# A change to a kernel

A Trainium2 kernel in Tile. Each change is traced through the code before it is run; then its result is given, and at the end why.

## The inputs

From the reference program:

~~~python
kernel_name = 'mk_perceiver_d2_seqx_r2_9aad09'
~~~

The reference program's inputs, by name, type and shape:

~~~text
x: float32 [16, 64, 512]
ctx_512: float32 [16, 1601, 256]
L0_xattn_Wq: float32 [512, 512]
L0_xattn_bq: float32 [512]
L0_xattn_Wk: float32 [256, 512]
L0_xattn_bk: float32 [512]
L0_xattn_Wv: float32 [256, 512]
L0_xattn_bv: float32 [512]
L0_xattn_Wo: float32 [512, 512]
L0_xattn_bo: float32 [512]
L0_attn_W_logA: float32 [16, 1, 32]
L0_attn_b_logA: float32 [16, 1]
L0_attn_W_XBC: float32 [16, 160, 32]
L0_attn_b_XBC: float32 [16, 160]
L0_attn_W_gate: float32 [16, 32, 32]
L0_attn_b_gate: float32 [16, 32]
L0_attn_W_out: float32 [512, 512]
L0_attn_b_out: float32 [512]
L0_ffn_router_w: float32 [16, 512]
L0_ffn_router_b: float32 [16]
L0_ffn_w1: float32 [2048, 512]
L0_ffn_b1: float32 [2048]
L0_ffn_w2: float32 [512, 2048]
L0_ffn_b2: float32 [512]
L1_xattn_Wq: float32 [512, 512]
L1_xattn_bq: float32 [512]
L1_xattn_Wk: float32 [256, 512]
L1_xattn_bk: float32 [512]
L1_xattn_Wv: float32 [256, 512]
L1_xattn_bv: float32 [512]
L1_attn_Wq: float32 [512, 64]
L1_attn_Wk: float32 [512, 64]
L1_attn_Wv: float32 [512, 512]
L1_ffn_w_gate: float32 [1536, 512]
L1_ffn_w_up: float32 [1536, 512]
L1_ffn_w_down: float32 [512, 1536]
~~~

## The kernel

This version passes the check below. Parts that the changes do not touch are left out, as marked.

~~~python
import math
from contextlib import ExitStack
import concourse.bass as bass
import concourse.tile as tile
from concourse import mybir
from concourse._compat import with_exitstack
from concourse.masks import make_identity
F32 = mybir.dt.float32
AF = mybir.ActivationFunctionType
ALU = mybir.AluOpType
AX = mybir.AxisListType
PSUM = bass.MemoryType.PSUM
P = 128
B, LQ, D = 16, 64, 512
NT = B * LQ
G = NT // P
LK, CD = 1601, 256
KC = (LK + P - 1) // P
KQ = ((0, 401), (401, 400), (801, 400), (1201, 400))
KB = ((0, 512), (512, 512), (1024, 512), (1536, 65))
NBLK, TOPK = 16, 4
FI = 1536
FC = FI // P
LN_EPS = 1e-5
NEG = -1.0e30
EARLY = 6
NORM0 = {18: (0,), 19: (1,), 20: (2,), 21: (3,), 30: (4, 5), 31: (6,)}
NPREP = 31
RND = 12582912.0
QMAX = 32767.0
C_BQ0, C_BK0, C_BB, C_BC, C_BG, C_B1, C_BQ1, C_BK1, NCOL = 0, 4, 8, 16, 24, 28, 44, 48, 52
R_BV0, R_BO0, R_BX, R_BOUT, R_B2, R_BV1, R_BA, R_RB, NROW = (
    0, 512, 1024, 1536, 2048, 2560, 3072, 3088, 3104)
def nkeys(c):
    return min(P, LK - c * P)
@with_exitstack
def perceiver_kernel(ctx: ExitStack, tc: tile.TileContext, x_d, ctxT_d, ctx_d, cols_d, rows_d,
# ... lines 38 to 41 left out
    def pool(stack, name, bufs=1, side="left", **kw):
        return stack.enter_context(
            tc.tile_pool(name=name, bufs=bufs, side=side, reuse_waits="tile", **kw))
    def mm(out, lhsT, rhs, start=True, stop=True):
        pe.matmul(out, lhsT=lhsT, rhs=rhs, start=start, stop=stop)
    turn = [0]
    def evac(out, in_):
        turn[0] += 1
        if turn[0] % 2:
            v.tensor_copy(out, in_)
        else:
            s.copy(out, in_)
    const = pool(ctx, "const")
    small = pool(ctx, "small", bufs=4)
    x = const.tile([P, G, D], F32, name="x", tag="x")
    cols = const.tile([P, NCOL], F32, name="cols", tag="cols")
    nc.sync.dma_start(out=cols, in_=cols_d)
    ident = const.tile([P, P], F32, name="ident", tag="ident")
    make_identity(nc, ident)
    eps = const.tile([P, 1], F32, name="eps", tag="eps")
    gp.memset(eps, LN_EPS)
    def col(at, n=1):
        return cols[:, at:at + n]
    early = ctx.enter_context(ExitStack())
    wpool = pool(early, "wpool", bufs=3, side="right")
    rpool = pool(early, "rpool", side="right")
    def load_w(name, src):
        n = src.shape[1]
        t = wpool.tile([P, n], F32, name=name, tag="w", padded_shape=[P, 2080])
        nc.sync.dma_start(out=t, in_=src)
        return t
    wkv0 = wpool.tile([P, 2048], F32, name="wkv0", tag="w", padded_shape=[P, 2080])
    nc.sync.dma_start(out=wkv0[:, :1024], in_=wkv0_d[:, :1024])
    rows = rpool.tile([P, NROW], F32, name="rows", tag="rows")
    def row(at, n=D):
        return rows[:, at:at + n]
    xnT = const.tile([P, 4, NT], F32, name="xnT", tag="xnT")
    lnp = pool(ctx, "lnp", bufs=2)
    st = const.tile([P, G, 6], F32, name="st", tag="st")
    mv = const.tile([P, G, 2], F32, name="mv", tag="mv")
    rstd = const.tile([P, G], F32, name="rstd", tag="rstd")
    def free(ins):
        return ins
    def ln_stats(g, pin=free):
        pin(v.bn_stats(st[:, g, :], x[:, g, :]))
        pin(v.bn_aggr(mv[:, g, :], st[:, g, :]))
    def ln_scale(g0, g1, pin=free):
        pin(s.activation(rstd[:, g0:g1], mv[:, g0:g1, 1], AF.Sqrt, bias=eps))
        pin(v.reciprocal(rstd[:, g0:g1], rstd[:, g0:g1]))
    def ln_norm(g, pin=free):
        xn = lnp.tile([P, D], F32, name="xn", tag="xn")
        pin(v.tensor_scalar(xn, x[:, g, :], mv[:, g, 0:1], rstd[:, g:g + 1],
                            ALU.subtract, ALU.mult))
        return xn
    def ln_transpose(g, xn, ps_pool, pin=free, dst=None, seen=None):
        ps = ps_pool.tile([P, 4, P], F32, name="ps", tag="mm")
        for c in range(4):
            pin(pe.transpose(ps[:, c, :], xn[:, c * P:(c + 1) * P], ident))
        dst = xnT if dst is None else dst
        pin(s.copy(dst[:, :, g * P:(g + 1) * P], ps))
        if seen is not None:
            seen(g, ps)
    def ln_out(g, ps_pool, **kw):
        ln_transpose(g, ln_norm(g), ps_pool, **kw)
    def add_rows(bias):
        for g in range(G):
            gp.tensor_tensor(x[:, g, :], x[:, g, :], bias, ALU.add)
    dram = pool(ctx, "dram", space=bass.MemoryType.DRAM)
    grid = [dram.tile([P, 512], F32, name=f"grid{n}", tag=f"grid{n}") for n in range(3 * FC)]
    pieces = ([wgate_d[f * P:(f + 1) * P, :] for f in range(FC)]
              + [wup_d[f * P:(f + 1) * P, :] for f in range(FC)]
              + [wdown_d[o * P:(o + 1) * P, k * 512:(k + 1) * 512]
                 for o in range(4) for k in range(3)])
    raw = {}
    def piece_load(n, prep):
        w = prep.tile([P, 16, 32], F32, name="w", tag="wraw")
        raw[n] = (w, prep.tile([P, 16], F32, name="wsc", tag="wsc"),
                  prep.tile([P, 16], F32, name="winv", tag="winv"))
        nc.sync.dma_start(out=w, in_=pieces[n].rearrange("p (b i) -> p b i", b=16))
    def piece_scale(n, pin=free):
        w, sc, inv = raw[n]
        pin(v.tensor_reduce(sc, w, AX.X, ALU.max, apply_absolute_value=True))
        pin(v.tensor_scalar(sc, sc, 1.0 / 7.0, 1e-12, ALU.mult, ALU.max))
        pin(v.reciprocal(inv, sc))
        pin(gp.tensor_tensor(w, w, inv.unsqueeze(2).to_broadcast([P, 16, 32]), ALU.mult))
    def piece_round(n, pin=free):
        w, sc, inv = raw.pop(n)
        pin(v.tensor_scalar(w, w, RND, RND, ALU.add, ALU.subtract))
        pin(gp.tensor_tensor(w, w, sc.unsqueeze(2).to_broadcast([P, 16, 32]), ALU.mult))
        nc.sync.dma_start(out=grid[n], in_=w.rearrange("p b i -> p (b i)"))
    with ExitStack() as st1:
        ctxp = pool(st1, "ctxp", bufs=2)
        qop = pool(st1, "qop")
        qo = xnT
        ctxT = {}
        def load_ctx(b):
            ctxT[b] = ctxp.tile([P, 2, LK], F32, name="ctxT", tag="ctxT")
            nc.sync.dma_start(out=ctxT[b], in_=ctxT_d[b].rearrange("(c p) k -> p c k", p=P))
        ones = qop.tile([P, P], F32, name="ones", tag="ones")
        gp.memset(ones, 1.0)
        ktp = pool(st1, "ktp", bufs=2)
        vp = pool(st1, "vp", bufs=2 * KC)
        ps_mm = pool(st1, "ps_mm", bufs=2, space=PSUM)
        pin = tc.keep_in_program_order
        def pmm(out, lhsT, rhs, start=True, stop=True):
            pin(pe.matmul(out, lhsT=lhsT, rhs=rhs, start=start, stop=stop))
        kts, vts, sts, rms, nms, accs, avs = {}, {}, {}, {}, {}, {}, {}
        def k_proj(u, i, z):
            b, c = u // 2, 2 * (u % 2) + i
            o, n = KQ[z]
            if z == 0:
                kts[u, i] = ktp.tile([P, LK], F32, name="kt", tag="kt")
            ps = ps_mm.tile([P, 512], F32, name="ps", tag="mm")
            for d in range(2):
                pmm(ps[:, :n], wkv0[:, 0, d, c * P:(c + 1) * P], ctxT[b][:, d, o:o + n],
                    d == 0, d == 1)
            pin(s.activation(kts[u, i][:, o:o + n], ps[:, :n], AF.Identity, bias=col(C_BK0 + c)))
        def v_proj(u, k):
            n = nkeys(k)
            b, e = u // 2, 256 * (u % 2)
            t = vts[u, k] = vp.tile([P, 256], F32, name="vt", tag="vt")
            ps = ps_mm.tile([P, 256], F32, name="ps", tag="mm")
            for i in range(2):
                pmm(ps[:n, :], ctxT[b][:, i, k * P:k * P + n], wkv0[:, 1, i, e:e + 256],
                    i == 0, i == 1)
            pin(v.tensor_tensor(t[:n, :], ps[:n, :], row(R_BV0 + e, 256)[:n, :], ALU.add))
        def flat(u):
            return sts[u]
        def by_head(t):
            return t.rearrange("p (r i j q) -> p r j i q", r=2, i=2, j=2)
        def scores(u, g):
            ks = range(4 * g, min(4 * g + 4, KC))
            m = nkeys(ks[-1])
            if g == 0:
                sts[u] = stp.tile([P, KC, 512], F32, name="st", tag="st")
            st = sts[u]
            sc = ps_sc.tile([P, 2, 4, 2 * P], F32, name="sc", tag="sc")
            for k in ks:
                for i in range(2):
                    for r in range(2):
                        rows_ = slice(64 * r, 64 * r + 64)
                        pmm(sc[:m, r, k - ks[0], i * P:(i + 1) * P],
                            kts[u, i][rows_, k * P:k * P + m], qds[u % 2][rows_, i, :])
            for r in range(2):
                pin(s.copy(st[:m, ks[0]:ks[-1] + 1, r * 256:(r + 1) * 256], sc[:m, r, 0:len(ks)]))
        def diagonal(u):
            b, c = u // 2, 2 * (u % 2)
            for j in range(4):
                r = slice(32 * j, 32 * j + 32)
                pin(gp.tensor_copy(qds[u % 2][r, :, (j % 2) * LQ:(j % 2 + 1) * LQ],
                                   qo[r, c:c + 2, b * LQ:(b + 1) * LQ]))
        def running_max(u, k):
            f = flat(u)
            if k == 2:
                rms[u] = mxp.tile([P, 2, 512], F32, name="rm", tag="rm")
                pin(v.tensor_tensor(rms[u], f[:, 0:2, :], f[:, 2:4, :], ALU.max))
            elif k + 1 < KC:
                pin(v.tensor_tensor(rms[u], rms[u], f[:, k:k + 2, :], ALU.max))
            else:
                m = nkeys(k)
                pin(v.tensor_tensor(rms[u][:m, 0], rms[u][:m, 0], f[:m, k, :], ALU.max))
        def maxima(u):
            ps = ps_mx.tile([P, 4, P], F32, name="mt", tag="mx")
            for j in range(4):
                pin(pe.transpose(ps[:, j, :], rms[u][:, 0, j * P:(j + 1) * P], ident))
            nms[u] = mxp.tile([P, 4], F32, name="nm", tag="nm", bufs=2)
            pin(v.tensor_reduce(nms[u], ps, AX.X, ALU.max, negate=True))
        def shift(u):
            nb = ps_mx.tile([P, 4, P], F32, name="nb", tag="mx")
            for j in range(4):
                pin(pe.transpose(nb[:, j, :], nms[u][:, j:j + 1].to_broadcast([P, P]), ident))
            nb = nb.rearrange("p j e -> p (j e)")
            f = flat(u)
            for k in range(0, KC, 2):
                n = min(2, KC - k)
                m = nkeys(k + n - 1)
                pin(v.tensor_tensor(f[:m, k:k + n, :], f[:m, k:k + n, :],
                                    nb[:m].unsqueeze(1).to_broadcast([m, n, 512]), ALU.add))
        def exps(u, k):
            n = min(2, KC - k)
            m = nkeys(k + n - 1)
            f = flat(u)
            pin(s.activation(f[:m, k:k + n, :], f[:m, k:k + n, :], AF.Exp))
            if u == 2 * B - 1:
                return
            if k == 2:
                accs[u] = mxp.tile([P, 2, 512], F32, name="acc", tag="acc")
                pin(gp.tensor_tensor(accs[u], f[:, 0:2, :], f[:, 2:4, :], ALU.add))
            elif 2 < k and n == 2:
                pin(gp.tensor_tensor(accs[u], accs[u], f[:, k:k + 2, :], ALU.add))
            elif n == 1:
                pin(gp.tensor_tensor(accs[u][:, 0], accs[u][:, 0], accs[u][:, 1], ALU.add))
                pin(gp.tensor_tensor(accs[u][:m, 0], accs[u][:m, 0], f[:m, k, :], ALU.add))
        def attend(u, i):
            st = sts[u]
            if i == 0:
                avs[u] = ps_av.tile([P, 2, 2, LQ], F32, name="av", tag="av")
            for k in range(KC):
                n = nkeys(k)
                for j in range(4):
                    e = (4 * i + j) * 32
                    pmm(avs[u][32 * j:32 * j + 32, 0, i, :], vts[u, k][:n, e:e + 32],
                        by_head(st[:n, k, :])[:, j // 2, j % 2, i, :], k == 0, k == KC - 1)
        def sum_up(u, parts):
            for z, (t, n) in enumerate(parts):
                for j in range(4):
                    pmm(avs[u][32 * j:32 * j + 32, 1, :, :], ones[:n, 0:32],
                        by_head(t[:n, :])[:, j // 2, j % 2, :, :], z == 0, z == len(parts) - 1)
        def divide(u):
            b, hf = u // 2, u % 2
            rs = mxp.tile([P, 2, LQ], F32, name="rs", tag="rs")
            pin(v.reciprocal(rs, avs[u][:, 1]))
            pin(v.tensor_tensor(qo[:, 2 * hf:2 * hf + 2, b * LQ:(b + 1) * LQ], avs[u][:, 0], rs,
                                ALU.mult))
        def project(g):
            po = ps_mm.tile([P, 512], F32, name="ps", tag="mm")
            for i in range(4):
                pmm(po, qo[:, i, g * P:(g + 1) * P], wo0[:, i, :], i == 0, i == 3)
            pin(v.tensor_tensor(x[:, g, :], x[:, g, :], po, ALU.add))
        U = 2 * B
        ctxT[0] = ctxp.tile([P, 2, LK], F32, name="ctxT", tag="ctxT")
        for z, (o, n) in enumerate(KQ):
            nc.sync.dma_start(out=ctxT[0][:, :, o:o + n], in_=ctxT_d[0, :, o:o + n].rearrange(
                "(c p) k -> p c k", p=P))
            if z == 0:
                for g in range(G):
                    nc.sync.dma_start(out=x[:, g, :], in_=x_d[g * P:(g + 1) * P, :])
        wq0 = load_w("wq0", wq0_d).rearrange("p (c e) -> p c e", c=4)
        nc.sync.dma_start(out=wkv0[:, 1024:], in_=wkv0_d[:, 1024:])
        nc.sync.dma_start(out=rows, in_=rows_d.partition_broadcast(P))
        wkv0 = wkv0.rearrange("p (k c e) -> p k c e", k=2, c=2)
        load_ctx(1)
        for z in range(4):
            for i in range(2):
                k_proj(0, i, z)
        with ExitStack() as stq:
            xtp = pool(stq, "xtp0")
            psq = pool(stq, "psq0", bufs=4, space=PSUM)
            xn0 = xtp.tile([P, 4, NT], F32, name="xn0", tag="xn0")
            for g in range(G):
                ln_stats(g)
            ln_scale(0, G)
            for g in range(G):
                ln_out(g, psq, dst=xn0)
            for h in range(2):
                for e in range(4):
                    ps = psq.tile([P, 512], F32, name="ps", tag="mm")
                    for c in range(4):
                        mm(ps, wq0[:, c, e * P:(e + 1) * P], xn0[:, c, h * 512:(h + 1) * 512],
                           c == 0, c == 3)
                    v.tensor_scalar(qo[:, e, h * 512:(h + 1) * 512], ps, col(C_BQ0 + e),
                                    1.0 / math.sqrt(32), ALU.add, ALU.mult)
        for k in range(EARLY):
            v_proj(0, k)
        wo0 = wpool.tile([P, 4, D], F32, name="wo0", tag="w", padded_shape=[P, 4, 520])
        for m in range(4):
            for r in range(2):
                j = 2 * (m % 2) + r
                nc.sync.dma_start(
                    out=wo0[32 * j:32 * j + 32, m // 2::2, :],
                    in_=wo0_d[32 * m:32 * m + 32].rearrange(
                        "p (g r e) -> p g r e", g=2, r=2)[:, :, r, :])
        stp = pool(st1, "stp", bufs=2)
        mxp = pool(st1, "mxp")
        prep = pool(st1, "prep1", bufs=2)
        qds = [mxp.tile([P, 2, P], F32, name="qd", tag=f"qd{i}") for i in range(2)]
        for t in qds:
            pin(gp.memset(t, 0.0))
        ps_sc = pool(st1, "ps_sc", space=PSUM)
        ps_av = pool(st1, "ps_av", space=PSUM)
        ps_mx = pool(st1, "ps_mx", space=PSUM)
        for u in range(U + 1):
            old, new = u >= 1, u < U
            k_at = iter(range(0, KC, 2))
            def next_exps(n):
                for _ in range(n if old else 0):
                    exps(u - 1, next(k_at))
            def next_k(i, z):
                if old and new:
                    k_proj(u, i, z)
            def next_v(*ks):
                for k in ks:
                    if old or k >= EARLY:
                        v_proj(u, k)
            if new:
                diagonal(u)
            if u < G:
                pin(gp.tensor_tensor(x[:, u, :], x[:, u, :], row(R_BO0), ALU.add))
            normed = [(g, ln_norm(g, pin)) for g in NORM0.get(u, ())]
            next_k(0, 0)
            if old:
                maxima(u - 1)
            next_k(0, 1)
            if old:
                shift(u - 1)
            next_k(0, 2)
            for g, xn in normed:
                ln_transpose(g, xn, ps_mm, pin)
            next_k(0, 3)
            for z in range(4):
                next_k(1, z)
                next_exps((1, 1, 0, 2)[z])
            if not new:
                next_exps(3)
                attend(u - 1, 0)
                attend(u - 1, 1)
                sum_up(u - 1, [(flat(u - 1)[:, k, :], nkeys(k)) for k in range(KC)])
                divide(u - 1)
                break
            if old and u <= NPREP:
                piece_round(u - 1, pin)
            if u < NPREP:
                piece_load(u, prep)
            next_v(0, 1)
            scores(u, 0)
            next_exps(2)
            next_v(2, 3)
            running_max(u, 2)
            next_v(4, 5)
            if u >= 2 and (u - 2) % 4 == 3:
                g = (u - 2) // 4
                project(g)
                ln_stats(g, pin)
                if g in (3, 6):
                    ln_scale(0 if g == 3 else 4, g + 1, pin)
            scores(u, 1)
            next_exps(1)
            next_v(6, 7)
            running_max(u, 4)
            next_v(8)
            running_max(u, 6)
            next_v(9)
            if u < NPREP:
                piece_scale(u, pin)
            if old:
                attend(u - 1, 0)
            scores(u, 2)
            next_v(10, 11)
            running_max(u, 8)
            next_v(12)
            running_max(u, 10)
            scores(u, 3)
            if u % 2 and u // 2 + 2 < B:
                load_ctx(u // 2 + 2)
            if old:
                attend(u - 1, 1)
                sum_up(u - 1, [(accs[u - 1][:, 0], P)])
            running_max(u, 12)
            pin(v.tensor_tensor(rms[u][:, 0], rms[u][:, 0], rms[u][:, 1], ALU.max))
            if old:
                divide(u - 1)
        project(G - 1)
        ln_stats(G - 1)
        ln_scale(G - 1, G)
        wm = load_w("wm", wm_d)
        wout = load_w("wout", wout_d).rearrange("p (c e) -> p c e", c=4)
    ffn0 = ctx.enter_context(ExitStack())
    w1p = pool(ffn0, "w1p", side="right")
    w1 = w1p.tile([P, 4, 2048], F32, name="w1", tag="w1")
    nc.sync.dma_start(out=w1, in_=w1_d.rearrange("p (c f) -> p c f", c=4))
    with ExitStack() as st2:
        big = pool(st2, "big2")
        upto = big.tile([P, LQ], F32, name="upto", tag="upto")
        later = big.tile([P, P], F32, name="later", tag="later")
        gp.memset(upto, 1.0)
        gp.memset(later, 1.0)
        for at in (0, 64):
            gp.affine_select(out=upto[at:at + 64], in_=upto[at:at + 64], pattern=[[1, LQ]],
                             compare_op=ALU.is_ge, fill=0.0, base=0, channel_multiplier=-1)
        gp.affine_select(out=later, in_=later, pattern=[[-1, P]], compare_op=ALU.is_gt,
                         fill=0.0, base=0, channel_multiplier=1)
        gp.memset(later[64:128, 0:64], 0.0)
        wXA = big.tile([P, 4, 132], F32, name="wXA", tag="wXA")
        nc.sync.dma_start(out=wXA[:, :, 0:128],
                          in_=wm_d[:, 0:512].rearrange("p (c e) -> p c e", c=4))
        nc.sync.dma_start(out=wXA[:, :, 128:132],
                          in_=wm_d[:, 2048:2064].rearrange("p (c e) -> p c e", c=4))
        wB = wm[:, 512:1024].rearrange("p (c e) -> p c e", c=4)
        wC = wm[:, 1024:1536].rearrange("p (c e) -> p c e", c=4)
        wG = wm[:, 1536:2048].rearrange("p (c e) -> p c e", c=4)
        gT = big.tile([P, 4, NT], F32, name="gT", tag="gT")
        X = big.tile([P, G, D], F32, name="X", tag="X")
        la = big.tile([P, G, 16], F32, name="la", tag="la")
        bcp = pool(st2, "bcp")
        tmp = pool(st2, "tmp2", bufs=2)
        ps2 = pool(st2, "ps2", bufs=2, space=PSUM)
        pw2 = pool(st2, "pw2", bufs=3, space=PSUM)
        def wide(name):
            return pw2.tile([P, 2, 512], F32, name=name, tag="wide")
        def make_x(g):
            t = slice(g * P, (g + 1) * P)
            ps = wide("pxa")
            for c in range(4):
                mm(ps[:, c // 2, (c % 2) * 132:(c % 2) * 132 + 132], xnT[:, c, t], wXA[:, c, :])
            pv = ps[:, :, 0:264].rearrange("p h (c e) -> p h c e", c=2)
            xb = tmp.tile([P, D], F32, name="xb", tag="xb")
            v.tensor_tensor(xb.rearrange("p (h c e) -> p h c e", h=2, c=2), pv[:, :, :, 0:128],
                            row(R_BX).rearrange("p (h c e) -> p h c e", h=2, c=2), ALU.add)
            s.activation(X[:, g, :], xb, AF.Silu)
            v.tensor_tensor(la[:, g, :].rearrange("p (h c e) -> p h c e", h=2, c=2),
                            pv[:, :, :, 128:132],
                            row(R_BA, 16).rearrange("p (h c e) -> p h c e", h=2, c=2), ALU.add)
        def make_gate(h):
            t = slice(h * 512, (h + 1) * 512)
            for c in range(4):
                ps = ps2.tile([P, 512], F32, name="ps", tag="mm")
                mm(ps, wG[:, c, :], xnT[:, c, t])
                v.tensor_scalar(gT[:, c, t], ps, col(C_BG + c), None, ALU.add)
        bcs = {}
        def make_bc(h):
            BT = bcp.tile([P, 8, 512], F32, name="BT", tag="BT")
            CT = bcp.tile([P, 8, 512], F32, name="CT", tag="CT")
            bcs[h] = BT, CT
            t = slice(h * 512, (h + 1) * 512)
            for c in range(4):
                for t_, w_, b_ in ((BT, wB, C_BB), (CT, wC, C_BC)):
                    ps = wide("pbc")
                    for r in range(2):
                        k = slice(64 * r, 64 * r + 64)
                        mm(ps[:, r, :], w_[k, c, :], xnT[k, c, t])
                    for r in range(2):
                        pair = 2 * c + r
                        s.activation(t_[:, pair, :], ps[:, r, :], AF.Silu, bias=col(b_ + pair))
        def front(g):
            BT, CT = bcs[g // 4]
            shape = [P, 2, 8, LQ]
            upto4 = upto.unsqueeze(1).unsqueeze(1).to_broadcast(shape)
            lah = la[:, g, :].rearrange("p (m r) -> p r m", r=2).unsqueeze(3).to_broadcast(shape)
            rt = tmp.tile(shape, F32, name="rt", tag="rt")
            gp.tensor_tensor(rt, upto4, lah, ALU.mult)
            pd = wide("pd")
            for r in range(2):
                mm(pd[:, r, :], later, rt[:, r].rearrange("p m i -> p (m i)"))
            pg = wide("pg")
            for m in range(8):
                for r in range(2):
                    k = slice(64 * r, 64 * r + 64)
                    for b in range(2):
                        at = (g % 4) * P + 64 * b
                        mm(pg[64 * b:64 * b + 64, r, m * LQ:(m + 1) * LQ],
                           BT[k, m, at:at + LQ], CT[k, m, at:at + LQ])
            ea = tmp.tile(shape, F32, name="ea", tag="ea")
            s.activation(ea.rearrange("p r m i -> p r (m i)"), pd, AF.Exp)
            mt = tmp.tile(shape, F32, name="mt", tag="mt")
            v.tensor_tensor(mt, pg.rearrange("p r (m i) -> p r m i", m=8), upto4, ALU.mult)
            v.tensor_tensor(mt, mt, ea, ALU.mult)
            return g, mt
        def back(g, mt):
            py = wide("py")
            pv = py[:, :, 0:256].rearrange("p b (c i) -> p b c i", c=4)
            for c in range(4):
                for b in range(2):
                    k = slice(64 * b, 64 * b + 64)
                    for j in range(4):
                        head = 4 * c + j
                        mm(pv[32 * j:32 * j + 32, b, c, :], X[k, g, head * 32:head * 32 + 32],
                           mt[k, head % 2, head // 2, :])
            gv = gT[:, :, g * P:(g + 1) * P].rearrange("p c (b i) -> p b c i", b=2)
            v.tensor_tensor(gv, gv, pv, ALU.mult)
            po = ps2.tile([P, 512], F32, name="ps", tag="mm")
# ... lines 502 to 533 left out
    def load_T(g):
        for b in (2 * g, 2 * g + 1) if g < G else ():
            cT[b] = (ctxb if g % 2 else ctxa).tile([P, 2, LK], F32, name="cT", tag="cT")
            nc.sync.dma_start(out=cT[b], in_=ctxT_d[b].rearrange("(c p) k -> p c k", p=P))
    with ExitStack() as st3:
        big = pool(st3, "big3")
        rw = big.tile([P, 4, NBLK], F32, name="rw", tag="rw")
        nc.sync.dma_start(out=rw, in_=rw_d.rearrange("p (c f) -> p c f", c=4))
        w2 = big.tile([P, NBLK, D], F32, name="w2", tag="w2")
# ... lines 543 to 545 left out
        before = big.tile([P, NBLK, NBLK], F32, name="before", tag="before")
# ... lines 547 to 549 left out
        rwz = big.tile([P, 4, 32], F32, name="rwz", tag="rwz")
        gp.memset(rwz, 0.0)
        gp.tensor_copy(rwz[:, :, :NBLK], rw)
        four = big.tile([P, 32], F32, name="four", tag="four")
        v.tensor_reduce(four, ident.rearrange("p (c i) -> p i c", c=4), AX.X, ALU.add)
        keepT = big.tile([NBLK, NT], F32, name="keepT", tag="keepT")
        kept = dram.tile([NBLK, NT], F32, name="kept", tag="kept")
# ... lines 557 to 564 left out
        lg = tmp.tile([P, G, NBLK], F32, name="lg", tag="lg", bufs=1)
        def route(q):
            pr = psr.tile([P, 512], F32, name="pr", tag="pr")
            for c in range(4):
                mm(pr[32 * c:32 * c + 32, :], rwz[:, c, :], xnT[:, c, q * 512:(q + 1) * 512])
            lp = tmp.tile([P, 512], F32, name="lp", tag="xn")
            s.copy(lp, pr)
            pr = psr.tile([P, 4, NBLK], F32, name="pl", tag="pr")
            for k in range(4):
# ... lines 574 to 580 left out
            gt = tmp.tile(shape, F32, name="gt", tag="gt", bufs=1)
            eq = tmp.tile(shape, F32, name="eq", tag="eq", bufs=1)
# ... lines 583 to 586 left out
            rank = tmp.tile([P, 4, NBLK], F32, name="rank", tag="rank", bufs=1)
            v.tensor_reduce(rank, gt, AX.X, ALU.add)
            v.tensor_scalar(rank, rank, TOPK - 0.5, None, ALU.is_lt)
            pr = psr.tile([NBLK, 4, P], F32, name="pt", tag="pr")
            for i in range(4):
                pe.transpose(pr[:, i, :], rank[:, i, :], ident)
            s.copy(keepT[:, q * 512:(q + 1) * 512], pr.rearrange("p a b -> p (a b)"))
            nc.sync.dma_start(out=kept[:, q * 512:(q + 1) * 512],
                              in_=keepT[:, q * 512:(q + 1) * 512])
        def load_mask(n):
            q, i = divmod(n, NBLK)
            if q < 2:
                masks[n] = mkp.tile([P, 2, 512], F32, name="mk", tag="mk")
                nc.sync.dma_start(
                    out=masks[n],
                    in_=kept[i:i + 2, q * 512:(q + 1) * 512].partition_broadcast(P))
# ... lines 603 to 605 left out
        for q in range(2):
            t = slice(q * 512, (q + 1) * 512)
            hT = hp.tile([P, NBLK, 512], F32, name="hT", tag="hT")
            for i in range(NBLK):
                ps = ps3.tile([P, 512], F32, name="ps", tag="mm")
# ... lines 611 to 622 left out
                if not q and i == 3:
                    route(1)
                if not q and 2 <= i < 2 + len(todo):
                    piece_load(todo[i - 2], prep)
                if not q and 3 <= i < 3 + len(todo):
                    piece_scale(todo[i - 3])
                if not q and 4 <= i < 4 + len(todo):
                    piece_round(todo[i - 4])
            if q:
# ... lines 632 to 634 left out
            for k in range(4):
                g = 4 * q + k
                po = ps3.tile([P, 512], F32, name="ps", tag="mm")
# ... lines 638 to 648 left out
    with ExitStack() as st4:
# ... lines 650 to 652 left out
        def load_N(g):
            full = (KC - 1) * P
            for b in (2 * g, 2 * g + 1) if g < G else ():
                cN[b] = ctxn.tile([P, KC, CD], F32, name="cN", tag="cN")
                nc.sync.dma_start(out=cN[b][:, :KC - 1, :],
                                  in_=ctx_d[b, :full].rearrange("(k p) c -> p k c", p=P))
                nc.sync.dma_start(out=cN[b][:LK - full, KC - 1, :], in_=ctx_d[b, full:])
        load_N(0)
        load_T(1)
# ... lines 662 to 665 left out
        qtT = qp.tile([P, 2, NT], F32, name="qtT", tag="qtT")
        qbk = qp.tile([P, G], F32, name="qbk", tag="qbk")
        def folded_q(h, ps_pool, mm):
            t = slice(h * 512, (h + 1) * 512)
            for c2 in range(2):
                ps = ps_pool.tile([P, 512], F32, name="ps", tag="mm")
                for c in range(4):
                    mm(ps, W[:, c, c2 * P:(c2 + 1) * P], xnT[:, c, t], c == 0, c == 3)
                s.activation(qtT[:, c2, t], ps, AF.Identity, bias=bias[:, c2:c2 + 1])
        with ExitStack() as stq:
# ... lines 676 to 678 left out
            wqT = xtp.tile([P, 4, D], F32, name="wqT", tag="wqT")
            W = wq1[:, :, 0:CD]
            for e in range(4):
                ps = psq.tile([P, 4, P], F32, name="ps", tag="mm")
# ... lines 683 to 685 left out
            for h in range(2):
                ps = psq.tile([P, 2, CD], F32, name="ps", tag="mm")
# ... lines 688 to 693 left out
            bias = qp.tile([P, 3], F32, name="bias", tag="bias")
            pb = psq.tile([P, 3], F32, name="pb", tag="mm")
# ... lines 696 to 701 left out
            wb = xtp.tile([P, D], F32, name="wb", tag="wb")
            ps = psq.tile([P, D], F32, name="ps", tag="mm")
            for e in range(4):
                mm(ps, col(C_BK1 + e).to_broadcast([P, P]), wqT[:, e, :], e == 0, e == 3)
            s.copy(wb, ps)
            folded_q(0, psq, mm)
            sums = xtp.tile([P, G + 1], F32, name="sums", tag="sums")
            v.tensor_reduce(sums[:, G:], wb, AX.X, ALU.add)
            for g in range(G):
                xw = xnp.tile([P, D], F32, name="xw", tag="xw")
# ... lines 712 to 721 left out
        ps_av = pool(st4, "ps_av4", space=PSUM)
        ps_mm = pool(st4, "ps_mm4", bufs=3, space=PSUM)
        es4, sm4, at4, us4 = {}, {}, {}, {}
        def scores4(g):
            sc = ps_sc.tile([P, 4 * 512], F32, name="sc", tag="sc")
            for o, n in KB:
                for c in range(2):
                    for r in range(2):
                        b = 2 * g + r
                        pmm(sc[64 * r:64 * r + 64, o:o + n], qtT[:, c, b * LQ:(b + 1) * LQ],
                            cT[b][:, c, o:o + n], c == 0, c == 1)
            top = small.tile([P, 1], F32, name="top", tag="top")
            v.tensor_reduce(top, sc[:, :LK], AX.X, ALU.max)
            sh = small.tile([P, 1], F32, name="sh", tag="sh")
            v.tensor_tensor(top, top, qbk[:, g:g + 1], ALU.add)
            v.tensor_tensor(sh, qbk[:, g:g + 1], top, ALU.subtract)
            es4[g] = ep4.tile([P, LK], F32, name="es", tag="es")
            sm4[g] = small.tile([P, 1], F32, name="sm", tag="sm")
            s.activation(es4[g], sc[:, :LK], AF.Exp, bias=sh, accum_out=sm4[g])
        def transpose4(g):
            at = at4[g] = atp4.tile([P, KC, P], F32, name="at", tag="at")
            for k0 in range(0, KC, 4):
                ks = range(k0, min(k0 + 4, KC))
                ps = ps_mm.tile([P, 4, P], F32, name="ps", tag="mm")
                for k in ks:
                    n = nkeys(k)
                    pin(pe.transpose(ps[:n, k - k0, :], es4[g][:, k * P:k * P + n], ident))
                n = nkeys(ks[-1]) if len(ks) == 1 else P
                evac(at[:n, k0:k0 + len(ks), :], ps[:n, :len(ks), :])
        def attend4(g):
            u = ps_av.tile([P, CD], F32, name="u", tag="u")
            for k in range(KC):
                n = nkeys(k)
                for r in range(2):
                    pmm(u[64 * r:64 * r + 64, :], at4[g][:n, k, 64 * r:64 * r + 64],
                        cN[2 * g + r][:n, k, :], k == 0, k == KC - 1)
            rs = small.tile([P, 1], F32, name="rs1", tag="rs1")
            v.reciprocal(rs, sm4[g])
            us4[g] = ep4.tile([P, CD], F32, name="us", tag="us", bufs=1)
            v.tensor_scalar(us4[g], u, rs, None, ALU.mult)
        def turn4(g):
            ps = ps_mm.tile([P, 2, P], F32, name="ps", tag="mm")
            for c in range(2):
                pin(pe.transpose(ps[:, c, :], us4[g][:, c * P:(c + 1) * P], ident))
            us4[g] = ep4.tile([P, 2, P], F32, name="uT", tag="uT", bufs=1)
            s.copy(us4[g], ps)
        def output4(g):
            po = ps_mm.tile([P, 512], F32, name="ps", tag="mm")
            for c in range(2):
                pmm(po, us4[g][:, c, :], wv1[:, c, :], c == 0, c == 1)
            v.tensor_tensor(x[:, g, :], x[:, g, :], po, ALU.add)
            ln_stats(g)
        scores4(0)
        folded_q(1, ps_mm, pmm)
        for g in range(G):
            if g + 1 < G:
# ... lines 778 to 788 left out
            if g >= 4:
                ln_out(g - 4, ps_mm, pin=pin)
        ln_scale(4, 7)
        turn4(G - 1)
        output4(G - 1)
        for g in (4, 5, 6):
            ln_out(g, ps_mm, pin=pin)
        ln_scale(G - 1, G)
    early.close()
    mx = const.tile([P, 5, 24], F32, name="mx", tag="mx")
    def absmax(i, k, in_):
        axis = AX.XY if len(in_.shape) == 3 else AX.X
        v.tensor_reduce(mx[:, i, k:k + 1], in_, axis, ALU.max, apply_absolute_value=True)
    wug = pool(ctx, "wug", side="right", bufs=2)
    wst = pool(ctx, "wst", side="right", bufs=4)
    wgT = wug.tile([P, 4, FI], F32, name="wgT", tag="wf")
    wuT = wug.tile([P, 4, FI], F32, name="wuT", tag="wf")
    def transposed_grid(n, dst, ps_pool, evac=evac):
        w = wst.tile([P, 512], F32, name="w", tag="wraw")
        nc.sync.dma_start(out=w, in_=grid[n])
        ps = ps_pool.tile([P, 4, P], F32, name="psw", tag="psw")
        for c in range(4):
            pe.transpose(ps[:, c, :], w[:, c * P:(c + 1) * P], ident)
        evac(dst, ps)
    with ExitStack() as st5:
        big = pool(st5, "big5")
        wqk = big.tile([P, 4, P], F32, name="wqk", tag="wqk")
        nc.sync.dma_start(out=wqk, in_=wqk_d.rearrange("p (c e) -> p c e", c=4))
        wv2 = big.tile([P, 4, D], F32, name="wv2", tag="wv2")
        nc.sync.dma_start(out=wv2, in_=wv2_d.rearrange("p (c e) -> p c e", c=4))
        mask5 = big.tile([P, P], F32, name="mask5", tag="mask5")
# ... lines 820 to 823 left out
        QT = big.tile([64, NT], F32, name="QT", tag="QT")
        KT = big.tile([64, NT], F32, name="KT", tag="KT")
        V = big.tile([P, G, D], F32, name="V", tag="V")
# ... lines 827 to 831 left out
        def next_jobs(n):
            for _ in range(n):
                transposed_grid(*jobs.pop(0), psw)
        eT5, rs5 = {}, {}
        def scores5(h):
            t = slice(h * 512, (h + 1) * 512)
            ps = ps5.tile([P, 512], F32, name="ps", tag="mm")
            for c in range(4):
                mm(ps, wqk[:, c, :], xnT[:, c, t], c == 0, c == 3)
            v.tensor_copy(QT[:, t], ps[0:64, :])
            s.copy(KT[:, t], ps[64:128, :])
            sc = ps5.tile([P, 4, P], F32, name="sc", tag="mm")
            for k in range(4):
                t = slice(h * 512 + k * P, h * 512 + (k + 1) * P)
                mm(sc[:, k, :], QT[:, t], KT[:, t])
            sm = tmp.tile([P, 4, P], F32, name="sm5", tag="sm5")
            v.tensor_tensor(sm, sc, mask5.unsqueeze(1).to_broadcast([P, 4, P]), ALU.add)
            nm = small.tile([P, 4], F32, name="nm5", tag="nm5")
            v.tensor_reduce(nm, sm, AX.X, ALU.max, negate=True)
            v.tensor_scalar(nm, nm, 0.125, None, ALU.mult)
            den = small.tile([P, 4], F32, name="den", tag="den")
# ... lines 853 to 855 left out
            rs5[h] = small.tile([P, 4], F32, name="rs5", tag="rs5")
            v.reciprocal(rs5[h], den)
            return sm
        def turn5(h, sm):
            ps = ps5.tile([P, 4, P], F32, name="ps", tag="mm")
            for k in range(4):
                pe.transpose(ps[:, k, :], sm[:, k, :], ident)
            eT5[h] = tmp.tile([P, 4, P], F32, name="eT", tag="eT")
            evac(eT5[h], ps)
        def values5(*gs):
            for g in gs:
                ps = ps5.tile([P, 512], F32, name="ps", tag="mm")
                for c in range(4):
                    mm(ps, xnT[:, c, g * P:(g + 1) * P], wv2[:, c, :], c == 0, c == 3)
                evac(V[:, g, :], ps)
                next_jobs(2)
        def attend5(*gs):
            for g in gs:
                h, k = divmod(g, 4)
                po = ps5.tile([P, 512], F32, name="ps", tag="mm")
                mm(po, eT5[h][:, k, :], V[:, g, :])
                v.scalar_tensor_tensor(x[:, g, :], po, rs5[h][:, k:k + 1], x[:, g, :], ALU.mult,
                                       ALU.add)
                ln_stats(g)
        def norm6(g, ps_pool):
            ln_out(g, ps_pool, seen=lambda g, ps: absmax(0, g, ps))
# ... lines 882 to 905 left out
    with ExitStack() as st6:
        big = pool(st6, "big6")
        gate = big.tile([P, FC, NT], F32, name="gate", tag="gate")
        up = big.tile([P, FC, NT], F32, name="up", tag="up")
        rnd = big.tile([P, 1], F32, name="rnd", tag="rnd")
        neg = big.tile([P, 1], F32, name="neg", tag="neg")
# ... lines 912 to 915 left out
        def grid_of(i, n, unit=None):
            m = small.tile([P, 1], F32, name="qm", tag="qm")
            v.tensor_reduce(m, mx[:, i, :n], AX.X, ALU.max)
            pm = psc.tile([P, P], F32, name="pm", tag="pm")
            pe.transpose(pm, m.to_broadcast([P, P]), ident)
            a = small.tile([P, 1], F32, name="qa", tag="qa")
            v.tensor_reduce(a, pm, AX.X, ALU.max)
            st = small.tile([P, 1], F32, name="qs", tag=f"qs{i}", bufs=1)
            inv = small.tile([P, 1], F32, name="qi", tag=f"qi{i}", bufs=1)
            if unit is not None:
                v.tensor_tensor(a, a, unit, ALU.mult)
            v.tensor_scalar(st, a, 1.0 / QMAX, 1e-12, ALU.mult, ALU.max)
            v.reciprocal(inv, st)
            if unit is not None:
                v.tensor_tensor(inv, inv, unit, ALU.mult)
            return st, inv
        with ExitStack() as sta:
            ps6 = pool(sta, "ps6", bufs=5, space=PSUM)
            psw = pool(sta, "psw6", bufs=2, space=PSUM)
            for g in range(4, G):
                norm6(g, ps6)
                for _ in range(2):
                    transposed_grid(*jobs.pop(0), psw, s.copy)
            sx, ix = grid_of(0, G)
            for h in range(2):
# ... lines 941 to 944 left out
            def products(i, w_, dst, f):
                for h in range(2):
                    ps = ps6.tile([P, 512], F32, name="ps", tag="mm")
                    for c in range(4):
                        mm(ps, w_[:, c, f * P:(f + 1) * P],
                           xnT[:, c, h * 512:(h + 1) * 512], c == 0, c == 3)
                    s.copy(dst[:, f, h * 512:(h + 1) * 512], ps)
                    absmax(i, 2 * f + h, ps)
            def silu(f):
                gt = gate[:, f, :]
                s.activation(gt, gt, AF.Identity, bias=rnd, scale=ig)
                v.tensor_scalar(gt, gt, RND, None, ALU.subtract)
                sm = tmp.tile([P, NT], F32, name="sm", tag="sm")
                s.activation(sm, gt, AF.Sigmoid, scale=sg)
                v.tensor_scalar(sm, sm, 65535.0 / 65536.0, RND / 65536.0, ALU.min, ALU.add)
                v.scalar_tensor_tensor(gt, sm, RND / 65536.0, gt, ALU.subtract, ALU.mult)
                absmax(3, f, gt)
            def down_weights(f, ps_pool, evac):
                o, k = divmod(f, 3)
                transposed_grid(2 * FC + f, wdT[:, 4 * k:4 * k + 4, o * P:(o + 1) * P], ps_pool,
                                evac)
# ... lines 966 to 968 left out
            wdT = wug.tile([P, FC, D], F32, name="wdT", tag="wf")
            for f in range(FC):
                products(2, wuT, up, f)
                for k in range((4 * f + 2) // 3, min((4 * f + 6) // 3, FC)):
                    silu(k)
                if f < 4:
# ... lines 975 to 981 left out
            both = small.tile([P, 1], F32, name="both", tag="both")
            v.tensor_tensor(both, sp, su, ALU.mult)
            for f in range(FC):
                s.activation(up[:, f, :], up[:, f, :], AF.Identity, bias=rnd, scale=iu)
                if f >= 4:
                    down_weights(f, psw, s.copy)
                if f % 3 == 1:
                    s.activation(up[:, f, :], up[:, f, :], AF.Identity, bias=neg)
# ... lines 990 to 999 left out
        def result(g, po):
            ot = tmp.tile([P, D], F32, name="ot", tag="ot")
            v.scalar_tensor_tensor(ot, po, so, x[:, g, :], ALU.mult, ALU.add)
            nc.sync.dma_start(out=out_d[g * P:(g + 1) * P, :], in_=ot)
        pos = [pd6.tile([P, D], F32, name="po", tag="po") for _ in range(G - 1)]
# ... lines 1005 to 1010 left out
        last = psc.tile([P, D], F32, name="po", tag="pm")
        for f in range(FC):
            mm(last, gate[:, f, (G - 1) * P:], wdT[:, f, :], f == 0, f == FC - 1)
        for g in range(G - 1):
            result(g, pos[g])
        result(G - 1, last)
def _layouts(a):
    import numpy as np
    def rows_p(w):
        n = w.shape[0] // P
        return w.reshape(n, P, -1).transpose(1, 0, 2).reshape(P, -1)
    def cols_p(b):
        return b.reshape(-1, P).T
    def pairs_p(b):
        return b.reshape(8, P).T
    W = a["L0_attn_W_XBC"]
    bX = a["L0_attn_b_XBC"]
    def block_diagonal(w, width):
        out = np.zeros((4, 32, 4, width), w.dtype)
        o = w.shape[1]
        for j in range(4):
            at = (j * o) % width
            out[j, :, :, at:at + o] = w[j::4].transpose(2, 0, 1)
        return out.reshape(P, 4 * width)
# ... lines 1035 to 1069 left out
def kernel(**inputs):
# ... lines 1071 to 1077 left out
    for name, a in _layouts({k: _np.asarray(t) for k, t in inputs.items()}).items():
        arrays[f"in_{name}_dram"] = a
        args.append(nc.dram_tensor(f"in_{name}_dram", a.shape, _mybir.dt.from_np(a.dtype),
                                   kind="ExternalInput").ap())
    args.append(nc.dram_tensor("out_0_dram", (NT, D), F32, kind="ExternalOutput").ap())
# ... lines 1083 to 1087 left out
~~~

## The check

Each version is built for the chip and then run in the instruction-level simulator with its race detector on. The run must end, and the outputs must be finite and agree with the reference within bounds. A version can fail by a data race, a semaphore race, a deadlock, NaN or inf, wrong values, a read of memory that it has not written, or a refusal by the build. The simulator fills memory that was never written with NaN and refuses most reads of bytes that still belong to an earlier tile. Tile gives a tile its slot at its first write; tiles of one tag take their slots in the order in which the code first writes them, while other ready work may be reordered; a deadlock over slots is found when the kernel is built.

## Change 1, to the kernel above

~~~diff
--- before.py
+++ after.py
@@ -170,20 +170,29 @@
         def by_head(t):
             return t.rearrange("p (r i j q) -> p r j i q", r=2, i=2, j=2)
         def scores(u, g):
-            ks = range(4 * g, min(4 * g + 4, KC))
-            m = nkeys(ks[-1])
+            ks = range(4 * g, 4 * g + 4)
+            last = KC - 1
             if g == 0:
                 sts[u] = stp.tile([P, KC, 512], F32, name="st", tag="st")
             st = sts[u]
             sc = ps_sc.tile([P, 2, 4, 2 * P], F32, name="sc", tag="sc")
-            for k in ks:
+            def one_chunk(out, k):
+                n = nkeys(k)
                 for i in range(2):
                     for r in range(2):
                         rows_ = slice(64 * r, 64 * r + 64)
-                        pmm(sc[:m, r, k - ks[0], i * P:(i + 1) * P],
-                            kts[u, i][rows_, k * P:k * P + m], qds[u % 2][rows_, i, :])
+                        pmm(out[:n, r, i * P:(i + 1) * P],
+                            kts[u, i][rows_, k * P:k * P + n], qds[u % 2][rows_, i, :])
+            for k in ks:
+                one_chunk(sc[:, :, k - ks[0], :], k)
+            if last == ks[-1] + 1:
+                tail = ps_mx.tile([P, 2, 2 * P], F32, name="scl", tag="mx")
+                one_chunk(tail, last)
             for r in range(2):
-                pin(s.copy(st[:m, ks[0]:ks[-1] + 1, r * 256:(r + 1) * 256], sc[:m, r, 0:len(ks)]))
+                pin(s.copy(st[:, ks[0]:ks[-1] + 1, r * 256:(r + 1) * 256], sc[:, r]))
+            if last == ks[-1] + 1:
+                pin(s.copy(st[:nkeys(last), last, :],
+                           tail[:nkeys(last)].rearrange("p r e -> p (r e)")))
         def diagonal(u):
             b, c = u // 2, 2 * (u % 2)
             for j in range(4):
@@ -355,9 +364,8 @@
             next_v(0, 1)
             scores(u, 0)
             next_exps(2)
-            next_v(2, 3)
+            next_v(2, 3, 4, 5)
             running_max(u, 2)
-            next_v(4, 5)
             if u >= 2 and (u - 2) % 4 == 3:
                 g = (u - 2) // 4
                 project(g)
@@ -366,28 +374,24 @@
                     ln_scale(0 if g == 3 else 4, g + 1, pin)
             scores(u, 1)
             next_exps(1)
-            next_v(6, 7)
+            next_v(6, 7, 8, 9)
             running_max(u, 4)
-            next_v(8)
             running_max(u, 6)
-            next_v(9)
             if u < NPREP:
                 piece_scale(u, pin)
+            scores(u, 2)
             if old:
                 attend(u - 1, 0)
-            scores(u, 2)
+                attend(u - 1, 1)
+                sum_up(u - 1, [(accs[u - 1][:, 0], P)])
+            running_max(u, 8)
+            running_max(u, 10)
             next_v(10, 11)
-            running_max(u, 8)
+            running_max(u, 12)
+            pin(v.tensor_tensor(rms[u][:, 0], rms[u][:, 0], rms[u][:, 1], ALU.max))
             next_v(12)
-            running_max(u, 10)
-            scores(u, 3)
             if u % 2 and u // 2 + 2 < B:
                 load_ctx(u // 2 + 2)
-            if old:
-                attend(u - 1, 1)
-                sum_up(u - 1, [(accs[u - 1][:, 0], P)])
-            running_max(u, 12)
-            pin(v.tensor_tensor(rms[u][:, 0], rms[u][:, 0], rms[u][:, 1], ALU.max))
             if old:
                 divide(u - 1)
         project(G - 1)
~~~

### Trace

1. The diff, hunk by hunk.
- Hunk 1, `scores`: `ks` is always four full chunks. The matmuls move into `one_chunk(out, k)`. When `last == ks[-1] + 1`, chunk 12 goes into a new PSUM tile `tail`, shape `[P, 2, 2 * P]`, pool `ps_mx`, tag `mx`. The `sc` copies cover all 128 partitions, and one new copy writes `st[:65, 12, :]` from `tail`.
- Hunk 2, loop: `next_v(2, 3, 4, 5)` comes before `running_max(u, 2)`. It touches tags `vt` and `mm`.
- Hunk 3, loop: `next_v(6, 7, 8, 9)` is merged. `scores(u, 2)` moves ahead of `attend(u - 1, 0)`, and `scores(u, 3)` is removed. `attend(u - 1, 1)` and `sum_up` move up. `next_v(10, 11)` and `next_v(12)` move down, and `load_ctx` follows them. It touches `sc`, `av`, `acc`, `rm`, `vt` and `ctxT`.

2. Indices in `scores`. KC = (1601 + 127) // 128 = 13, so `last` = 12 and `nkeys(12)` = 1601 − 1536 = 65.
- g = 0 gives ks 0..3 and g = 1 gives ks 4..7. The tests 12 == 4 and 12 == 8 are false.
- g = 2 gives ks 8..11, and 12 == 12 is true, so `tail` is made once per u.
- Chunks 0..11 have 128 keys each, so `sc[:, r]` is fully written before `s.copy(st[:, ..], sc[:, r])`.
- Chunk 12 reads `kts[u, i][rows_, 1536:1601]`, inside LK and written by `k_proj` z = 3 (1201..1600).
- The copy reads `tail[:65]` as `(r e)`, with column r·256 + i·128 + q. That matches `st[.., r * 256:(r + 1) * 256]`, so the layout of chunk 12 is unchanged.

3. Banks of `sc`. The tile holds 2·4·256 fp32 = 8192 bytes per partition, four banks.
- `sc[:, :, k - ks[0], :]` indexed by `r` starts at byte r·4096 + kk·1024 + i·512.
- So r = 0 writes banks 0 and 1, and r = 1 writes banks 2 and 3.
- The operands for r = 0 sit on partitions 0..63 and those for r = 1 on 64..127. The Trainium skill, page TensorE, says the row tile follows the start partition of `lhsT` and `rhs`, so these are two different row tiles.
- In `sc` the two row tiles never write a common bank.

4. Banks of `tail`. Do the two row tiles meet in one bank?
- The tile holds 2·256 fp32 = 2048 bytes, exactly one bank, in the single `mx` slot.
- `one_chunk(tail, 12)` issues four matmuls with `r` innermost:
  - i0 r0: bytes 0..511, operand rows 0..63.
  - i0 r1: bytes 1024..1535, operand rows 64..127.
  - i1 r0: bytes 512..1023, operand rows 0..63.
  - i1 r1: bytes 1536..2047, operand rows 64..127.
- Every output is `out[:65, ...]`, partitions 0..64, so all four touch quadrants 0, 1 and 2 of the same bank.
- The Trainium skill, page PSUM, states that different row tiles may not access one bank at the same time and that software has to synchronise them. It reports the collision error for such writes at four or more fp32 columns. Here each matmul writes 128 columns.

5. Does anything order those four matmuls?
- They are consecutive TensorE instructions, and their byte ranges are disjoint, so no data dependency joins them.
- `pmm` wraps each in `tc.keep_in_program_order`, which fixes the order of issue.
- The TensorE page says matmuls start and end in program order, but matmuls on distinct row groups run concurrently, starting about 4 ns apart. Program order therefore does not keep i0 r0 and i0 r1 apart in time.
- Tile gives two TensorE instructions queue order only. Separate banks come from separate live tiles or from the layout, as `r` outermost over 4096 bytes does in `sc`.
- No line puts a wait between the r = 0 and r = 1 writes. The conflict first arises at u = 0, in `scores(0, 2)`, and repeats for each u up to 31.

6. Written-bits in `tail`. Each matmul has `start=True, stop=True`, so it clears the bank's bits and overwrites its own columns. Nothing accumulates there, and the earlier columns keep their data. The flags add no second fault.

7. The `mx` slot. `ps_mx` has one buffer, and `mt` and `nb` are also 2048 bytes, so PSUM stays at 2 + 4 + 1 + 1 = 8 banks.
- The write order per trip is `mt`(u−1), `nb`(u−1), `tail`(u), then `mt`(u) on the next trip.
- `nb`(u−1) is last read by the VectorE adds in `shift(u - 1)`, early in the trip and before `scores(u, 2)`.
- `tail`(u) is last read by the ScalarE copy inside `scores(u, 2)`, before `maxima(u)`.
- At u = 0 `tail` is the first user of the slot. Each release precedes the next first write in program order, so no cycle forms.

8. The `vt` slots, `bufs = 2 * KC` = 26.
- At u = 0, `EARLY` makes tiles 0..5, and `next_v` adds 6..12: 13 tiles.
- At u = 1, tiles 0..9 are written before `attend(0, ·)`, giving 23 live. The old 13 are released after `attend(0, 1)`, then 10..12 are written.
- At a middle trip, `vts[u - 2]` were released in trip u − 1, so the peak is again 23.
- At u = 32 the loop breaks before any `next_v`. The count stays under 26.

9. Reads after the reorder.
- `running_max(u, 8)`, `(u, 10)` and `(u, 12)` read `st` chunks 8..12, all written in `scores(u, 2)`. The last reads `f[:65, 12, :]`, exactly the rows that the new copy writes.
- `attend(u - 1, ·)` and `sum_up` need all seven `exps(u - 1, k)`. The counts are 1 + 1 + 0 + 2, then 2, then 1, which makes 7, all issued before `scores(u, 2)`.
- `accs[u - 1][:, 0]` is finished by the `n == 1` branch at k = 12, before `sum_up`.
- `divide(u - 1)` still follows `sum_up`.

10. Accumulation in `av`. The order `attend(·, 0)`, `attend(·, 1)`, `sum_up` is kept. Each group per quadrant j opens with `k == 0` or `z == 0` and closes before the next group opens. The removed `scores(u, 3)` wrote only `sc`, and its single dependency, the copy into chunk 12, is replaced by the `tail` copy.

11. `ctxT`, two slots. At odd u, `load_ctx(u // 2 + 2)` takes the slot of `ctxT[u // 2]`. Its last reader is `v_proj(u, 12)`, and `next_v(12)` stands directly before the load. At u = 1 this loads b = 2 over b = 0, and at u = 27 it loads b = 15. The slot is released ahead of the write each time.

12. Weighing. Steps 2 and 6 to 11 close on printed lines. Steps 4 and 5 leave one fault: matmuls of two row tiles write the one bank of `tail` back to back, with queue order only. It does not depend on the schedule, since the four matmuls are pinned next to each other, and it is met at u = 0 before any output exists. The omitted parts do not bear on it. The forecast is a failure reported as a PSUM bank conflict between unordered TensorE writes. A refusal at build time for the same cause is less likely, and so is a pass.

Verdict before the run: it fails with a data race (chance of passing: 14 in 100).

### Result

The version failed with a data race.

~~~text
PsumBankConflict: PSUM bank conflict (core 0): PE WRITE(scl_488) and the earlier PE WRITE(scl_488) both use PSUM bank 7, partitions 0-31, and nothing orders them: the earlier instruction is PE instruction #149 and engine PE is only synchronized with PE instructions through #128. PSUM collision: two Tensor Engine matmuls from different row tiles (stationary operands at SBUF partitions 0 and 64, tiling mode 64x128) write the same PSUM bank quadrant (partitions 0-64 and 0-64) without ordering. The PE array runs different row tiles of one tiling mode concurrently; on trn2 this is NRT error 1004 (PSUM_COLLISION) at 4 or more fp32 columns per matmul and silently wrong sums at 1-2 columns.
Prior Instruction I-489 :  PE Matmult out=[dt.float32@scl_488_set:[[512, 65], [1, 128]]] in=[dt.float32@qd_382_set:[[256, 64], [1, 128]], dt.float32@kt_161_set+1536:[[1601, 64], [1, 65]]] start_tensor_calc=True stop_tensor_calc=True tile_size=(64, 128) tile_position=(0, 0) 
Current Instruction I-490 :  PE Matmult out=[dt.float32@scl_488_set+256:[[512, 65], [1, 128]]] in=[dt.float32@qd_382_set+16384:[[256, 64], [1, 128]], dt.float32@kt_161_set+104000:[[1601, 64], [1, 65]]] start_tensor_calc=True stop_tensor_calc=True tile_size=(64, 128) tile_position=(64, 0) 
~~~

## Trying a fix

Steps 4 and 5 found this fault. The message's two `scl_488` writes, I-489 at tile_position (0, 0) and I-490 at (64, 0), are the i0 r0 and i0 r1 matmuls into `tail`, both in bank 7. A repair must give each row tile its own bank while chunk 12 stays out of `sc`.

~~~diff
--- before.py
+++ after.py
@@ -177,21 +177,23 @@
             st = sts[u]
             sc = ps_sc.tile([P, 2, 4, 2 * P], F32, name="sc", tag="sc")
-            def one_chunk(out, k):
+            def one_chunk(outs, k):
                 n = nkeys(k)
                 for i in range(2):
                     for r in range(2):
                         rows_ = slice(64 * r, 64 * r + 64)
-                        pmm(out[:n, r, i * P:(i + 1) * P],
+                        pmm(outs[r][:n, i * P:(i + 1) * P],
                             kts[u, i][rows_, k * P:k * P + n], qds[u % 2][rows_, i, :])
             for k in ks:
-                one_chunk(sc[:, :, k - ks[0], :], k)
+                one_chunk([sc[:, r, k - ks[0], :] for r in range(2)], k)
             if last == ks[-1] + 1:
-                tail = ps_mx.tile([P, 2, 2 * P], F32, name="scl", tag="mx")
+                tail = [ps_mx.tile([P, 2 * P], F32, name="scl", tag="mx"),
+                        ps_mm.tile([P, 2 * P], F32, name="scr", tag="mm")]
                 one_chunk(tail, last)
             for r in range(2):
                 pin(s.copy(st[:, ks[0]:ks[-1] + 1, r * 256:(r + 1) * 256], sc[:, r]))
             if last == ks[-1] + 1:
-                pin(s.copy(st[:nkeys(last), last, :],
-                           tail[:nkeys(last)].rearrange("p r e -> p (r e)")))
+                for r in range(2):
+                    pin(s.copy(st[:nkeys(last), last, r * 256:(r + 1) * 256],
+                               tail[r][:nkeys(last)]))
         def diagonal(u):
             b, c = u // 2, 2 * (u % 2)
~~~

Row tile 0 now writes only the `mx` bank and row tile 64 only an `mm` bank, so no pair shares one. PSUM stays at 2 + 4 + 1 + 1 = 8 banks. The new risk is the `mm` slot: its older tile, from `v_proj(u, 8)`, is emptied earlier in program order, and the new tile is copied out before `next_v(10, 11)`, so no cycle forms. The two copies write all 512 columns of chunk 12. A pass is likely, short of a fault the first one hid in the reordered loop. Chance of passing: 88 in 100.

The patched version passed the check.

The run confirms that separate banks end the conflict and that no second fault shows under the check. It was not run on a chip. The patch cures the fault and keeps chunk 12 out of `sc`. The words "A repair must give each row tile its own bank" above are too strict: the message objects to writes "without ordering", so a wait on the earlier write would also answer it. It gives up the single copy, now two, and some freedom in `mm`: the `scr` tile waits for the slot of `v_proj(u, 8)`, and `v_proj(u, 11)` for its copy. The printed lines show no other place to mend.

## Why change 1 failed

The rule comes from the message and from the Trainium skill, page PSUM: matmuls from different row tiles of one tiling mode may not write one bank and quadrant without ordering. The passing kernel has the same matmul loop, with `r` innermost. There `sc` of shape `[P, 2, 4, 2 * P]` protects it by putting r = 1 4096 bytes past r = 0, two banks apart. That page reports error 1004 on a chip for such writes (not run on a chip for this kernel).

The trace in hindsight. Steps 4 and 5 decided it and hold.

Step 10 is false in "wrote only `sc`": `scores(u, 3)` also wrote `st[:65, 12, :]`, through two copies, one per `r`. The verdict was unaffected.

Step 5 took from the builder's behaviour, not from a printed line, that no wait joins the pair. The message confirms it, which settles the doubts about a refusal or a pass. The message names no trip; u = 0 is likely, since 148 PE instructions precede the first `tail` matmul in program order. The trace named no second fault, and the patched version passed without meeting one.

To carry over. When matmuls whose operands start at different partitions (here 0 and 64) are redirected into a new PSUM tile, compute the byte offset of each row tile's output. Check that no two row tiles of one tiling mode write the same 2 KiB bank in the same 32-partition quadrant unless a wait or an explicit drain orders them, because program order on TensorE does not separate them. Separate banks are the simple way.
